# A change to a kernel

A Trainium2 kernel in raw Bass. Each change is traced through the code before it is run; then its result is given, and at the end why.

## The inputs

From the reference program:

~~~python
kernel_name = 'mk_flamingo_gated_d2_seqx_r8_715ac1'
~~~

The reference program's inputs, by name, type and shape:

~~~text
x: float32 [8, 128, 256]
ctx_2048: float32 [8, 128, 256]
g_xattn: float32 [2]
g_ffn: float32 [2]
L0_xattn_Wq: float32 [256, 256]
L0_xattn_bq: float32 [256]
L0_xattn_Wk: float32 [256, 256]
L0_xattn_bk: float32 [256]
L0_xattn_Wv: float32 [256, 256]
L0_xattn_bv: float32 [256]
L0_xattn_Wo: float32 [256, 256]
L0_xattn_bo: float32 [256]
L0_ffn_router_w: float32 [256, 8]
L0_ffn_gate_w: float32 [8, 256, 512]
L0_ffn_up_w: float32 [8, 256, 512]
L0_ffn_down_w: float32 [8, 512, 256]
L1_xattn_q_w: float32 [256, 256]
L1_xattn_q_b: float32 [256]
L1_xattn_k_w: float32 [256, 256]
L1_xattn_k_b: float32 [256]
L1_xattn_v_w: float32 [256, 256]
L1_xattn_v_b: float32 [256]
L1_xattn_k_img_w: float32 [256, 256]
L1_xattn_k_img_b: float32 [256]
L1_xattn_v_img_w: float32 [256, 256]
L1_xattn_v_img_b: float32 [256]
L1_xattn_o_w: float32 [256, 256]
L1_xattn_o_b: float32 [256]
L1_xattn_norm_q_w: float32 [256]
L1_xattn_norm_k_w: float32 [256]
L1_xattn_norm_k_img_w: float32 [256]
L1_ffn_ln1_w: float32 [256]
L1_ffn_ln2_w: float32 [256]
L1_ffn_wq: float32 [256, 2048]
L1_ffn_wk: float32 [256, 2048]
L1_ffn_wv: float32 [256, 2048]
L1_ffn_wo: float32 [2048, 256]
L1_ffn_gate_w: float32 [16, 256]
L1_ffn_eg_w: float32 [16, 176, 256]
L1_ffn_eu_w: float32 [16, 176, 256]
L1_ffn_ed_w: float32 [16, 256, 176]
L1_ffn_sg_w: float32 [352, 256]
L1_ffn_su_w: float32 [352, 256]
L1_ffn_sd_w: float32 [256, 352]
~~~

## The kernel

This version passes the check below. Parts that the changes do not touch are left out, as marked.

~~~python
from contextlib import ExitStack
import concourse.bass as bass
from concourse import mybir
F32 = mybir.dt.float32
F32R = mybir.dt.float32r
BF16 = mybir.dt.bfloat16
ALU = mybir.AluOpType
ACT = mybir.ActivationFunctionType
AX = mybir.AxisListType
B, S, D = 8, 128, 256
P = 128
T = B * S
C = D // P
# ... lines 14 to 18 left out
HALF = T // 2
# ... lines 20 to 25 left out
SJ = -(-SI // P)
J1 = SJ + E1 * I1 // P
VEC = ["bv0", "bo0", "bk1", "bv1", "bo1", "nk1"]
COL = ["bk0", "bq0", "bq1", "nq1", "ln1", "ln2"]
class Chain:
    def __init__(self, eng, sem):
        self.eng, self.sem, self.base, self.n = eng, sem, 0, 0
    def link(self, ins):
        self.n += 1
        ins.then_inc(self.sem, 1)
        self.eng.wait_ge(self.sem, self.base + self.n)
# ... lines 37 to 39 left out
def after(eng, sem, n):
    if isinstance(n, int) and n <= 0:
        return
    eng.wait_ge(sem, n)
def build(nc, ctx_d, x_d, wx_d, vec_d, col_d, gate_d, rw0_d, rw1_d, moe0_d, moe1_d, attn_d, attnv_d, out_d):
    stack = ExitStack()
    with stack:
# ... lines 47 to 50 left out
        PS = stack.enter_context(nc.psum_tensor("PS", [P, 8, 512], F32))
        X = sb("X", [P, B, D])
# ... lines 53 to 57 left out
        tg = sb("tg", [P, 4])
        ident = sb("ident", [P, P])
# ... lines 60 to 64 left out
        earlier = sb("earlier", [P, P])
# ... lines 66 to 74 left out
        cols = sb("cols", [P, len(COL), C])
# ... lines 76 to 157 left out
        hhh = [sb(f"hhh{i}", [P, HALF], F32R, f) for i in range(2)]
        hhl = [sb(f"hhl{i}", [P, HALF], F32R, f) for i in range(2)]
        yT = sb("yT", [P, C, T], where=f)
# ... lines 161 to 181 left out
        wh = [sb(f"wh{i}", [P, 3 * D], F32R, g) for i in range(2)]
        wl = [sb(f"wl{i}", [P, 3 * D], F32R, g) for i in range(2)]
# ... lines 184 to 189 left out
        gate_in, vec_in, late_in, out_done = sem("gate_in"), sem("vec_in"), sem("late_in"), sem("out_done")
# ... lines 191 to 210 left out
        class f1:
# ... lines 212 to 231 left out
            w_split = sem("f1_w_split")
            g_done = sem("f1_g_done")
            u_done = sem("f1_u_done")
            d_done = sem("f1_d_done")
# ... lines 236 to 239 left out
            lo_done = sem("f1_lo_done")
            y_out = sem("f1_y_out")
            yt_done = sem("f1_yt_done")
            tile_out = sem("f1_tile_out")
        xs = [Xs(0), Xs(1)]
        class Es:
# ... lines 246 to 252 left out
            y_out = [sem("e_y_out0"), sem("e_y_out1")]
            xt_done, xt_ready, g_done, u_done, silu_done = (sem("e_" + k) for k in ("xt_done", "xt_ready", "g_done", "u_done", "silu_done"))
            h_ready, ht_done, ht_ready, d_done, y_ready = (sem("e_" + k) for k in ("h_ready", "ht_done", "ht_ready", "d_done", "y_ready"))
# ... lines 256 to 269 left out
        def barrier(eng, k):
            eng.drain().then_inc(phase_end, 1)
            eng.wait_ge(phase_end, 5 * k)
        def fill(n, bank):
            for _ in range(n):
                nc.tensor.matmul(PS[:, bank, :], zeros[:, 0:P], zeros[:, :], start=True, stop=True)
        def three(pe, out, wh_, wl_, xh_, xl_, first, last, **kw):
            nc.tensor.matmul(out, wh_, xh_, start=first, stop=False, **kw)
            nc.tensor.matmul(out, wh_, xl_, start=False, stop=False, **kw)
            return nc.tensor.matmul(out, wl_, xh_, start=False, stop=last, **kw)
# ... lines 280 to 301 left out
        def head_product(pe, h, par, which, half, si, cs=range(C)):
# ... lines 303 to 481 left out
        def xattn_act(act, L):
# ... lines 483 to 486 left out
            def copy(name, b, dst, n):
                nc.scalar.activation(dst, turn(name, b)[:, 0:n], ACT.Copy).then_inc(s.act_free, 1)
# ... lines 489 to 575 left out
        EARLY, MOST, FIRST = B // 2, B - 2, 2
        POWERS = [("ln1", 0, EARLY), ("ln1", EARLY, B), ("ln2", 0, MOST), ("ln2", MOST, B), ("ln3", 0, FIRST), ("ln3", FIRST, B),
                  ("ln4", 0, B)]
        INPUTS = [(0, 2), (2, 4), (4, MOST), (MOST, MOST + 1), (MOST + 1, B)]
        def power(pool, norm, b0=0):
            use = [(n, a) for n, a, _ in POWERS].index((norm, b0))
            b1 = POWERS[use][2]
            pool.wait_ge(stats_done, 1 + use)
            nc.gpsimd.tensor_tensor(rstd[:, b0:b1], ms[:, b0:b1], mhalf[:, b0:b1], ALU.pow).then_inc(rstd_done, 1)
        def powered(dve, norm, b0=0):
            dve.wait_ge(rstd_done, 1 + [(n, a) for n, a, _ in POWERS].index((norm, b0)))
        def input_moments(ch, k):
            b0, b1 = INPUTS[k]
# ... lines 589 to 591 left out
            nc.vector.tensor_scalar(in_ms[:, b0:b1].unsqueeze(2), mv[:, b0:b1, 1:2], 1.0 + RMS_EPS, RMS_EPS * LN_EPS, ALU.mult, ALU.add).then_inc(in_stats, 1)
        def input_power(pool, k):
            b0, b1 = INPUTS[k]
            pool.wait_ge(in_stats, k + 1)
            nc.gpsimd.tensor_tensor(in_rstd[:, b0:b1], in_ms[:, b0:b1], mhalf[:, b0:b1], ALU.pow).then_inc(in_power_done, 1)
        def input_rows(eng, b):
            eng.wait_ge(in_power_done, 1 + [b0 <= b < b1 for b0, b1 in INPUTS].index(True))
            eng_ = nc.gpsimd if b < MOST else nc.vector
            eng_.tensor_scalar(FX[:, b, :], X[:, b, :], mv[:, b, 0:1], in_rstd[:, b:b + 1], ALU.subtract, ALU.mult).then_inc(n_done if b < MOST else n_last, 1)
        def input_high(act, b):
            act.wait_ge(xs[1].turn_done, turn_no[1]["F", b] + 1)
            for c in range(C):
                m = nc.scalar.activation(tTh[:, c, b * S:(b + 1) * S], turn_bank(1, "F", b)[:, c * P:(c + 1) * P], ACT.Copy, scale=col("ln1", c))
            m.then_inc(thi_done, 1)
        def input_low(dve, b):
            dve.wait_ge(thi_done, b + 1)
            for c in range(C):
                m = nc.vector.scalar_tensor_tensor(out=tTl[:, c, b * S:(b + 1) * S], in0=turn_bank(1, "F", b)[:, c * P:(c + 1) * P], scalar=col("ln1", c),
                                                   in1=tTh[:, c, b * S:(b + 1) * S].bitcast(F32), op0=ALU.mult, op1=ALU.subtract)
            m.then_inc(xs[1].dve_free, 1)
        def moments(ch, b0, b1):
            for b in range(b0, b1):
                i = nc.vector.bn_aggr(mv[:, b, :], st[:, b, :])
            ch.link(i)
            nc.vector.tensor_scalar(ms[:, b0:b1].unsqueeze(2), mv[:, b0:b1, 1:2], LN_EPS, None, ALU.add).then_inc(stats_done, 1)
        def ln_scale(out, src, b, eng=None):
            return (eng or nc.vector).tensor_scalar(out, src, mv[:, b, 0:1], rstd[:, b:b + 1], ALU.subtract, ALU.mult)
        def xattn_dve(dve, L, ch):
# ... lines 620 to 623 left out
            def values(b):
                nc.vector.tensor_tensor(m_.v17[:, b % 3, :, 0:XD], turn("V", b)[:, 0:D].rearrange("p (h d) -> p h d", d=XD),
                                        vec("bv0").rearrange("p (h d) -> p h d", d=XD), ALU.add).then_inc(s.dve_free, 1)
            def softmax(b, g):
# ... lines 628 to 630 left out
                ch.link(nc.vector.tensor_reduce(m8, sc, AX.X, ALU.max))
                nc.vector.tensor_tensor(m_.prob[b % 2][:, 8 * g:8 * g + 8, :], sc, m8.unsqueeze(2).broadcast_to([P, 8, S]), ALU.subtract).then_inc(s.sub_done, 1)
            def normalise(b):
                o = turn("cx", b).rearrange("p (h d) -> p h d", d=32)
                ch.link(nc.vector.reciprocal(m_.rden[:, :].unsqueeze(2), o[:, :, XD:XD + 1]))
                nc.vector.tensor_tensor(m_.cx[:, :, :], o[:, :, 0:XD], m_.rden[:, :].unsqueeze(2).broadcast_to([P, XH, XD]), ALU.mult).then_inc(s.dve_free, 1)
            def query_mean(b):
                nc.vector.tensor_scalar(q_mean[:, b:b + 1], turn("Q2", b)[:, 0:1], XD / D, XD * RMS_EPS, ALU.mult, ALU.add).then_inc(s.dve_free, 1)
            def output(b):
                o = turn("O", b)
                dve.wait_ge(s.res_done, b + 1)
                nc.vector.scalar_tensor_tensor(out=X[:, b, :], in0=o[:, 0:D], scalar=tg[:, L:L + 1], in1=X[:, b, :], op0=ALU.mult, op1=ALU.add).then_inc(s.dve_free, 1)
                dve.wait_ge(s.dve_free, reads_no[L]["O", b])
                stats = nc.vector.bn_stats(st[:, b, :], X[:, b, :])
                if L and b + 1 in [b1 for _, b1 in INPUTS]:
                    ch.link(stats)
                    input_moments(ch, [b1 for _, b1 in INPUTS].index(b + 1))
                elif L == 0 and b >= MOST - 1:
# ... lines 649 to 668 left out
            for n in steps():
# ... lines 670 to 681 left out
                if n == B:
                    nc.vector.tensor_scalar(ms[:, :].unsqueeze(2), mv[:, :, 1:2], LN_EPS, None, ALU.add).then_inc(stats_done, 1)
# ... lines 684 to 693 left out
        def xattn_pool(pool, L):
            s, m_ = xs[L], xbs[L]
            def normed(b):
# ... lines 697 to 699 left out
                ln_scale(m_.xn[b % 2][:, :], X[:, b, :], b, nc.gpsimd).then_inc(s.ln_done, 1)
            def residual(b):
                pool.wait_ge(s.bo_scaled, 1)
                pool.wait_ge(s.ln_done, b + 1)
                nc.gpsimd.tensor_tensor(X[:, b, :], X[:, b, :], vec(f"bo{L}"), ALU.add).then_inc(s.res_done, 1)
            def masked_keys(b):
# ... lines 706 to 709 left out
                for odd in range(2):
                    m = nc.gpsimd.tensor_scalar(m_.k2T[b % 2][:, :, odd, :], k, pair_rows[:, odd:odd + 1], None, ALU.mult)
# ... lines 712 to 743 left out
        def xattn_sp(sp):
# ... lines 745 to 753 left out
            sp.dma_start(cols[:, :, :].rearrange("p a c -> p (a c)"), col_d).then_inc(col_in, 16)
# ... lines 755 to 759 left out
            sp.dma_start(vecs[:, 2:, :].rearrange("p a d -> p (a d)"), vec_d[2 * D:].partition_broadcast(P)).then_inc(late_in, 16)
            sp.dma_start(WX[1][:, :, :], wx_d[1]).then_inc(wx_in[1], 16)
            for b in range(CTX, B):
                expert_weights(2 * (b - CTX))
                load(b)
                expert_weights(2 * (b - CTX) + 1)
            sp.wait_ge(Es.zeroed, 1)
# ... lines 767 to 782 stand in the diff
        def moe_pe(pe):
            s = f1
            pe.wait_ge(late_in, 48)
            def logits():
                pe.wait_ge(s.t_done, 2 * C)
                for c in range(C):
                    for g in range(4):
                        m = nc.tensor.matmul(PS[32 * g:32 * g + E1, 3, 0:2 * S], rw[:, c, E0:], tT[:, c, 2 * S * g:2 * S * (g + 1)], start=(c == 0), stop=(c == C - 1))
                m.then_inc(s.lgt_done, 1)
            def logits_back():
                pe.wait_ge(s.lgt_ready, 1)
                for k in range(2):
                    m = nc.tensor.transpose(PS[:, 3, (2 + k) * S:(3 + k) * S], lgT[:, k * S:(k + 1) * S], ident[:, :])
                m.then_inc(s.lg_done, 1)
            def square_sums(half):
                pe.wait_ge(s.sq_done, 2 * half + 2)
                for t in range(4):
                    b = 4 * half + t
                    for c in range(C):
                        m = nc.tensor.matmul(PS[:, 2 + half, t * S:(t + 1) * S], yT[:, c, b * S:(b + 1) * S], ones[:, :], start=(c == 0), stop=(c == C - 1))
                m.then_inc(s.sums_done, 1)
            def scale_rows(half):
                pe.wait_ge(s.scale_done, half + 1)
                for t in range(4):
                    b = 4 * half + t
                    m = nc.tensor.matmul(PS[:, 1 + half, t * S:(t + 1) * S], rstd[:, b:b + 1].broadcast_to([P, P]), ident[:, :], start=True, stop=True)
                m.then_inc(s.scale_rows, 1)
            def product(u, half, par, mat, opening=False):
                after(pe, (s.silu_done, s.a_done)[mat], u)
                t0 = half * HALF
                for c in range(C):
# ... lines 814 to 816 left out
                    m = three(pe, PS[:, mat, :], wh[par][:, w0:w0 + P], wl[par][:, w0:w0 + P],
                              tTh[:, c, t0:t0 + HALF], tTl[:, c, t0:t0 + HALF], c == 0, c == C - 1)
# ... lines 819 to 823 left out
            fill(4, 3)
            pe.wait_ge(s.w_split, 2)
            product(0, 0, 0, 0, True)
            product(0, 0, 0, 1)
            logits()
            pe.wait_ge(s.tlo, 2 * C)
            def down(u, half, par, split):
                pe.wait_ge(s.w_split, split)
                pe.wait_ge(s.lo_done, u + 1)
                for c in range(C):
# ... lines 834 to 839 stand in the diff
                    u = 2 * j + half
                    for mat in range(2):
                        if not (is_first(j) and half == 0):
# ... lines 843 to 849 stand in the diff
                if isinstance(j, int) and j == SJ - 1:
                    pe.wait_ge(s.cw_done, 1)
# ... lines 852 to 863 stand in the diff
                act.wait_ge(wo_done, AH + half)
                for c in range(C):
                    after(act, s.weighted, (2 * half + 1) * c)
                    nc.scalar.activation(yT[:, c, half * HALF:(half + 1) * HALF], acc(half, c), ACT.Square).then_inc(s.sq_done, 1)
            for half in range(2):
                for c in range(C):
                    act.wait_ge(s.t_done, C * half + c + 1)
                    nc.scalar.activation(tTh[:, c, half * HALF:(half + 1) * HALF], tT[:, c, half * HALF:(half + 1) * HALF], ACT.Copy).then_inc(s.thi, 1)
            def tile(j, par, cnt):
                for half in range(2):
                    if is_first(j) and half:
                        act.wait_ge(s.lg_out, 1)
                        nc.scalar.activation(pr[:, :, :], lg[:, :, :], ACT.Exp).then_inc(s.ex_done, 1)
                    u = 2 * j + half
                    act.wait_ge(s.g_done, u + 1)
                    after(act, s.a_done, u - 1)
                    nc.scalar.activation(act_s[half][:, :], PS[:, 0, :], ACT.Silu).then_inc(s.silu_done, 1)
# ... lines 881 to 886 stand in the diff
                if isinstance(j, int) and j == SJ - 1:
# ... lines 888 to 894 stand in the diff
                return x.unsqueeze(2).broadcast_to([P, B, E1])
            def unit(u, half, shared, loads=None):
                dve.wait_ge(s.u_done, u + 1)
                dve.wait_ge(s.silu_done, u + 1)
                if shared:
                    v.tensor_tensor(hh[half][:, :], act_s[half][:, :], PS[:, 1, :], ALU.mult).then_inc(s.h_done, 1)
                    dve.wait_ge(s.h_done, u + 1)
                    dve.sem_inc(s.a_done, 1)
                else:
                    v.tensor_tensor(act_s[half][:, :], act_s[half][:, :], PS[:, 1, :], ALU.mult).then_inc(s.a_done, 1)
# ... lines 905 to 907 left out
                    v.tensor_tensor(hh[half][:, :], act_s[half][:, :], cwb[par][:, half * HALF:(half + 1) * HALF], ALU.mult).then_inc(s.h_done, 1)
                dve.wait_ge(s.hi_done, u + 1)
                split_lo(hhl[half][:, :], hh[half][:, :], hhh[half][:, :]).then_inc(s.lo_done, 1)
            def logits():
# ... lines 912 to 914 left out
                ch.link(v.tensor_reduce(most, scores, AX.X, ALU.max))
                v.tensor_tensor(lg[:, :, :].rearrange("p (g k) e -> p g k e", k=2), scores, most.unsqueeze(3).broadcast_to([P, 4, 2, E1]), ALU.subtract).then_inc(s.lg_out, 1)
            def probabilities():
                dve.wait_ge(s.ex_done, 1)
                ch.link(v.tensor_reduce(red[:, :], pr[:, :, :], AX.X, ALU.add))
                ch.link(v.reciprocal(red[:, :], red[:, :]))
                ch.link(v.tensor_tensor(pr[:, :, :], pr[:, :, :], wide(red[:, :]), ALU.mult))
# ... lines 922 to 926 left out
            def chosen():
# ... lines 928 to 931 left out
                ch.link(v.tensor_tensor(wk[:, :, :], wk[:, :, :], pr[:, :, :], ALU.mult))
            def weights():
                ch.link(v.tensor_reduce(red[:, :], wk[:, :, :], AX.X, ALU.add))
                ch.link(v.reciprocal(red[:, :], red[:, :]))
                v.tensor_tensor(cw[:, :, :], wk[:, :, :], wide(red[:, :]), ALU.mult).then_inc(s.cw_done, 1)
            for half in range(2):
                dve.wait_ge(wo_done, AH + half)
                for k, c in enumerate((1, 0)):
                    after(dve, s.sq_done, (2 * half + 1) * k)
                    v.tensor_scalar(tT[:, c, half * HALF:(half + 1) * HALF], acc(half, c), col("ln2", c), None, ALU.mult).then_inc(s.weighted, 1)
            dve.wait_ge(s.weighted, 4)
            for half in range(2):
                dve.wait_ge(s.sums_done, half + 1)
                v.tensor_scalar(ms[:, 4 * half:4 * half + 4].unsqueeze(2), PS[:, 2 + half, :].rearrange("p (t s) -> p t s", s=S)[:, :, 0:1], 1.0 / D, RMS_EPS, ALU.mult, ALU.add).then_inc(s.ms_done, 1)
            for half in range(2):
                cols_ = slice(half * HALF, (half + 1) * HALF)
                dve.wait_ge(s.scale_rows, half + 1)
                for c in range(C):
                    v.tensor_tensor(tT[:, c, cols_], tT[:, c, cols_], PS[:, 1 + half, :], ALU.mult).then_inc(s.t_done, 1)
# ... lines 951 to 957 left out
            with dve.Fori(0, (J1 - SJ) // 2) as i:
                for k in range(4):
                    unit(4 * i + 2 * SJ + k, k % 2, False, (1 - k // 2, i + 1))
        def moe_pool(pool):
            s = f1
            def split(j, par, a0, a1, k):
                nc.gpsimd.tensor_copy(wh[par][:, a0:a1], wraw[par][:, a0:a1]).then_inc(s.w_split, 1)
                pool_wait(pool, s.w_split, 4 * j + k + 1)
                nc.gpsimd.tensor_tensor(wl[par][:, a0:a1], wraw[par][:, a0:a1], wh[par][:, a0:a1].bitcast(F32), ALU.subtract).then_inc(s.w_split, 1)
            def tile(j, par, cnt):
                pool_wait(pool, s.w_in[par], 16 * cnt + 16)
                early = isinstance(j, int) and j < 2
                if not early:
                    pool_wait(pool, s.u_done, 2 * j - 2)
                split(j, par, 0, 2 * D, 0)
                if not early:
                    pool_wait(pool, s.d_done, 2 * j - 2)
                split(j, par, 2 * D, 3 * D, 2)
            tile(0, 0, 0)
            for half in range(2):
                b0, b1 = half * EARLY, (half + 1) * EARLY
                pool.wait_ge(s.ms_done, half + 1)
                nc.gpsimd.tensor_tensor(rstd[:, b0:b1], ms[:, b0:b1], mhalf[:, b0:b1], ALU.pow).then_inc(s.scale_done, 1)
            loop_tiles(pool, tile, 1)
        def moe_sp(sp):
            s = f1
            def weights(j):
                after(sp, s.w_split, 4 * j - 4)
                sp.dma_start(wraw[j % 2][:, :], moe1_d[j]).then_inc(s.w_in[j % 2], 16)
            def token_weights(r):
                j, (e0, left) = r + SJ, divmod(r * P, I1)
                cut = min(I1 - left, P)
                after(sp, s.h_done, 2 * j - 2 if r > 1 else 0)
# ... lines 991 to 994 left out
                    sp.dma_start(cwb[j % 2][p0:p1, :], cw_d[e].partition_broadcast(p1 - p0)).then_inc(s.cw_in[j % 2], 16)
            for j in range(SJ + 2):
                weights(j)
            sp.wait_ge(s.cwt_ready, 2)
            sp.dma_start(cw_d, cwT[:, :]).then_inc(s.cw_out, 16)
            sp.wait_ge(s.cw_out, 16)
            for r in range(J1 - SJ):
# ... lines 1002 to 1019 stand in the diff
            pairs = (SLOTS - 5) // 2
            with eng.Fori(0, pairs) as i:
                body(2 * i + 3, 1, i)
                body(2 * i + 4, 0, i)
            for j in (SLOTS - 2, SLOTS - 1):
                body(j, j % 2, pairs)
        def is_last(j):
            return isinstance(j, int) and j == SLOTS - 1
        def is_first(j):
            return isinstance(j, int) and j == 0
        def tile_rows(d, j):
            return d.rearrange("(j p) n -> j p n", p=P)[bass.ds(j, 1), :, :].rearrange("a p n -> (a p) n")
        def ffn_pe(pe):
            s = Es
            pe.wait_ge(late_in, 48)
            fill(3, 0)
            for b in range(B):
                pe.wait_ge(s.n_done, b + 1)
                after(pe, s.t_free, b - 3)
                for c in range(C):
                    m = nc.tensor.transpose(PS[:, 4 + b % 4, c * P:(c + 1) * P], FX[:, b, c * P:(c + 1) * P], ident[:, :])
# ... lines 1041 to 1046 left out
            fill(8, 0)
# ... lines 1048 to 1056 left out
            fill(7, 0)
            pe.wait_ge(s.ctx_in, 16 * C)
            pe.wait_ge(wx_in[1], 16)
            for b in range(MOST):
                after(pe, s.kv_free, 2 * b - 6)
                keys_values(b)
            def columns(par, loads):
                pe.wait_ge(s.xs_in[par], 16 * loads)
                for c in range(C):
                    m = nc.tensor.transpose(PS[:, 5, c * P:(c + 1) * P], xs_s[par][:, c * P:(c + 1) * P], ident[:, :])
                m.then_inc(s.xt_done, 1)
            def up(e, par, mat, done):
# ... lines 1069 to 1071 left out
                m.then_inc(done, 1)
            def turn_hidden(j):
                pe.wait_ge(s.h_ready, j + 1)
                for k in range(I0 // P):
                    m = nc.tensor.transpose(PS[:, 4, k * P:(k + 1) * P], hs[:, k * P:(k + 1) * P], ident[:, :])
                m.then_inc(s.ht_done, 1)
            def down(j, par):
                e = pe.value_load(ex[0:1, bass.ds(j, 1)], min_val=0, max_val=E0 - 1)
                pe.wait_ge(s.ht_ready, j + 1)
                w = WE[:, bass.ds(e, 1), 2 * C * I0:EW].rearrange("p a (k n) -> p (a k) n", n=D)
                for k in range(I0 // P):
                    m = nc.tensor.matmul(PS[:, 6 + par, 0:D], hT[:, k, :], w[:, k, :], start=(k == 0), stop=(k == I0 // P - 1))
                m.then_inc(s.d_done, 1)
            def tile(j, par, i):
# ... lines 1086 to 1093 left out
                if not is_first(j):
                    down(j - 1, 1 - par)
# ... lines 1096 to 1098 left out
            fill(10, 0)
            columns(0, 1)
            fill(2, 0)
            slots(pe, tile)
            turn_hidden(SLOTS - 1)
            down(SLOTS - 1, (SLOTS - 1) % 2)
            for b in range(MOST, B):
                keys_values(b)
            for b in range(B):
                if b == MOST:
                    pe.wait_ge(s.kt_free, 3)
                    fill(15, 2)
                pe.wait_ge(s.k1_ready, 1 if b < MOST else 2)
                after(pe, s.kt_free, b - 3)
                for c in range(C):
                    m = nc.tensor.transpose(PS[:, b % 4, c * P:(c + 1) * P], K1[:, b, c * P:(c + 1) * P], ident[:, :])
                m.then_inc(s.kt_done, 1)
        def key_columns(act, b0, b1):
            for b in range(b0, b1):
                act.wait_ge(Es.kt_done, b + 1)
                nc.scalar.activation(K1[:, b, :], PS[:, b % 4, 0:D], ACT.Copy).then_inc(Es.kt_free, 1)
        def ffn_act(act):
            s = Es
            for b in range(B):
                act.wait_ge(s.t_done, b + 1)
                nc.scalar.activation(rT[:, :, b * S:(b + 1) * S], column_bank(b), ACT.Copy).then_inc(s.t_free, 1)
            act.wait_ge(s.lg_done, 1)
            nc.scalar.activation(rexp[:, :, :].rearrange("p b e -> p (b e)"), PS[:, 2, 0:B * E0], ACT.Exp, scale=-1.0).then_inc(s.ex_done, 1)
            def columns(j, par):
                act.wait_ge(s.xt_done, j + 1)
                nc.scalar.activation(xsT[par][:, :, :].rearrange("p c s -> p (c s)"), PS[:, 5, 0:D], ACT.Copy).then_inc(s.xt_ready, 1)
            def hidden_columns(j):
                act.wait_ge(s.ht_done, j + 1)
                nc.scalar.activation(hT[:, :, :].rearrange("p k s -> p (k s)"), PS[:, 4, :], ACT.Copy).then_inc(s.ht_ready, 1)
# ... lines 1133 to 1145 left out
        def normalise_keys(dve, b0, b1, group):
            dve.wait_ge(Es.krs_done, group)
            for b in range(b0, b1):
                i = nc.vector.scalar_tensor_tensor(out=K1[:, b, :], in0=K1[:, b, :], scalar=krs8[:, b:b + 1], in1=vec("nk1"), op0=ALU.mult, op1=ALU.mult)
            i.then_inc(Es.k1_ready, 1)
        def add_experts(dve, ch, b):
            dve.wait_ge(Es.gathered[b], 16)
            ch.link(nc.vector.scalar_tensor_tensor(out=X[:, b, :], in0=FX[:, b, :], scalar=rmax[:, b:b + 1], in1=X[:, b, :], op0=ALU.mult, op1=ALU.add))
            stats = nc.vector.bn_stats(st[:, b, :], X[:, b, :])
            if b in (FIRST - 1, B - 1):
                ch.link(stats)
        def ffn_dve(dve, ch):
            s, v = Es, nc.vector
            powered(dve, "ln2")
            for b in range(B):
                if b == MOST:
                    powered(dve, "ln2", MOST)
                ln_scale(FX[:, b, :], X[:, b, :], b).then_inc(s.n_done, 1)
# ... lines 1164 to 1169 left out
            ch.link(v.tensor_scalar(rexp[:, :, :], rexp[:, :, :], 1.0, None, ALU.add))
            ch.link(v.reciprocal(route[:, :, :], rexp[:, :, :]))
            ch.link(v.tensor_reduce(rmax[:, :], route[:, :, :], AX.X, ALU.max))
            ch.link(v.tensor_tensor(rexp[:, :, :], route[:, :, :], rmax[:, :].unsqueeze(2).broadcast_to([P, B, E0]), ALU.is_equal))
            ch.link(v.tensor_tensor(rexp[:, :, :], rexp[:, :, :], rank8[:, :].unsqueeze(1).broadcast_to([P, B, E0]), ALU.mult))
            ch.link(v.tensor_reduce(rfirst[:, :], rexp[:, :, :], AX.X, ALU.max))
# ... lines 1176 to 1178 left out
            ch.link(v.tensor_tensor(sums_to[0][:, 4:, :], tokens_hot, hot[:, 0:B, :], ALU.add))
            ch.link(v.tensor_tensor(sums_to[1][:, 4:, :], sums_to[0][:, 4:, :], sums_to[0][:, 2:B + 2, :], ALU.add))
            v.tensor_tensor(sums_to[2][:, 4:, :], sums_to[1][:, 4:, :], sums_to[1][:, 0:B, :], ALU.add).then_inc(s.sums_done, 1)
            ch.link(v.tensor_scalar(rmax[:, :], rmax[:, :], tg[:, 2:3], None, ALU.mult))
            dve.wait_ge(s.place_done, 1)
            ch.link(v.tensor_copy(place[:, :, :].rearrange("p b e -> p (b e)"), PS[:, 3, 0:(B + 1) * E0]))
            ch.link(v.tensor_scalar(starts[:, :], place[:, B, :], 1.0 / P, None, ALU.mult))
            ch.link(v.tensor_tensor(more_than[:, :, :], starts[:, :].unsqueeze(2).broadcast_to([P, E0, B]),
                                    expert_ids[:, :].unsqueeze(1).broadcast_to([P, E0, B]), ALU.is_gt))
            ch.link(v.tensor_reduce(tiles_of[:, :], more_than[:, :, :], AX.X, ALU.add))
            ch.link(v.tensor_tensor(more_than[:, :, :], upto[:, :, :], tiles_of[:, :].unsqueeze(1).broadcast_to([P, E0, E0]), ALU.mult))
# ... lines 1190 to 1201 left out
            def keys_values(b0, b1):
                for b in range(b0, b1):
                    dve.wait_ge(s.kv_done, b + 1)
                    v.tensor_tensor(K1[:, b, :], kv_bank(b)[:, 0:D], vec("bk1"), ALU.add).then_inc(s.kv_free, 1)
                    v.tensor_tensor(V1[:, b, :, 0:XD], kv_bank(b)[:, D:2 * D].rearrange("p (h d) -> p h d", d=XD),
                                    vec("bv1").rearrange("p (h d) -> p h d", d=XD), ALU.add).then_inc(s.kv_free, 1)
# ... lines 1208 to 1213 left out
            v.tensor_tensor(scaled_bq[:, :], cols[:, 2, :], cols[:, 3, :], ALU.mult).then_inc(bias_done, 1)
            v.tensor_scalar(vec("bo1"), vec("bo1"), tg[:, 1:2], None, ALU.mult).then_inc(xs[1].bo_scaled, 1)
# ... lines 1216 to 1218 left out
            def output_rows(j, par, stores):
                dve.wait_ge(s.d_done, j + 1)
                after(dve, s.y_out[par], 16 * stores)
                v.tensor_copy(y_s[par][:, :], PS[:, 6 + par, 0:D]).then_inc(s.y_ready, 1)
            def tile(j, par, i):
                dve.wait_ge(s.u_done, j + 1)
                dve.wait_ge(s.silu_done, j + 1)
                v.tensor_tensor(hs[:, :], gs[par][:, :], PS[:, 2 + par, :], ALU.mult).then_inc(s.h_ready, 1)
# ... lines 1227 to 1232 left out
        def ffn_pool(pool):
# ... lines 1234 to 1240 left out
            def keys_power(b0, b1, group):
                pool.wait_ge(s.kms_done, group)
                nc.gpsimd.tensor_tensor(krs8[:, b0:b1], kms8[:, b0:b1], mhalf[:, b0:b1], ALU.pow).then_inc(s.krs_done, 1)
            keys_power(0, MOST, 1)
            for par in range(2):
                pool.wait_ge(s.y_out[par], 16 * ((SLOTS + 1 - par) // 2))
# ... lines 1247 to 1252 left out
        def ffn_sp(sp):
# ... lines 1254 to 1256 left out
            def store(j, par):
                sp.wait_ge(s.y_ready, j + 1)
                sp.dma_start(tile_rows(ys_d, j), y_s[par][:, :]).then_inc(s.y_out[par], 16)
# ... lines 1260 to 1275 left out
        def attn_pe(pe):
# ... lines 1277 to 1331 left out
            def residual(b0, b1):
                pe.wait_ge(z_done, b1)
# ... lines 1334 to 1374 left out
        def attn_act(act):
            def copy(dst, half, r, si, done):
                act.wait_ge(ring_done, r + 1)
                nc.scalar.activation(dst[:, half * HALF:(half + 1) * HALF], PS[:, si % 4, :], ACT.Copy).then_inc(done, 1)
# ... lines 1379 to 1384 left out
            def values(k, place, r, si):
                act.wait_ge(ring_done, r + 1)
                nc.scalar.activation(v4[:, place:place + 2, 2 * k * S:(2 * k + 2) * S].rearrange("p s (t d) -> p s t d", d=AD),
                                     PS[:, si % 4, :].rearrange("p (t s d) -> p s t d", s=2, d=AD), ACT.Copy).then_inc(ring_act, 1)
            def head(h, place, last=False, makes_values=True):
                par, n, late = place % 2, 1 - place % 2, 2 if last else 0
                r, si = PRE_RING + h * PER_RING - late, PRE_RING - late
                at, vt = (2, 4) if last else (6, 10 if makes_values else 8)
                for half in range(2):
                    exps(h, half)
                    if not last:
# ... lines 1396 to 1413 left out
            with act.Fori(0, LOOPS) as i:
# ... lines 1415 to 1419 left out
        def attn_dve(dve, ch):
            v = nc.vector
            def keys(dst, half, r, si):
                dve.wait_ge(ring_done, r + 1)
                v.tensor_copy(dst[:, half * HALF:(half + 1) * HALF], PS[:, si % 4, :]).then_inc(ring_dve, 1)
            def low_part(h, half, si):
                dve.wait_ge(ahi_done, 2 * h + half + 1)
                cols = slice(half * HALF, (half + 1) * HALF)
                split_lo(oTl[:, cols], PS[:, si % 4, :], oTh[:, cols]).then_inc(ring_dve, 1)
            def mask(h, half, r, si, d):
                dve.wait_ge(ring_done, r + 1)
                part = sm[:, 4 * half:4 * half + 4, :]
                v.tensor_tensor(part, PS[:, si % 4, :].rearrange("p (t s) -> p t s", s=S),
                                causal[:, :].unsqueeze(1).broadcast_to([P, 4, S]), ALU.add).then_inc(ring_dve, 1)
                dve.wait_ge(ring_dve, d + 1)
                m4 = nmx[:, 4 * half:4 * half + 4]
                ch.link(v.tensor_reduce(m4, part, AX.X, ALU.max))
                v.tensor_scalar(m4, m4, -(AD ** -0.5), None, ALU.mult).then_inc(masked, 1)
            def norm(h, half):
# ... lines 1439 to 1442 left out
                v.tensor_tensor(part, part, r4.unsqueeze(2).broadcast_to([P, 4, S]), ALU.mult).then_inc(norm_done, 1)
            def head(h, par, last=False, with_values=True):
                n, late = 1 - par, 2 if last else 0
                r, si, d = PRE_RING + h * PER_RING - late, PRE_RING - late, PRE_RD + PER_R * h
                step, vt = (1, 4) if last else (2, 10 if with_values else 8)
# ... lines 1448 to 1451 left out
                if not last:
# ... lines 1453 to 1461 left out
            with dve.Fori(0, LOOPS) as i:
# ... lines 1463 to 1469 left out
        def attn_pool(pool):
            def split(h, par, dst, src, n, k):
# ... lines 1472 to 1474 left out
            def value_weights(m):
                pool_wait(pool, av_in, 16 * m + 16)
                if isinstance(m, int) and m == 1:
                    pool_wait(pool, ring_done, PRE_RING)
                elif not (isinstance(m, int) and m == 0):
# ... lines 1480 to 1483 left out
            def head(h, par, cnt, first=False, pair=None):
# ... lines 1485 to 1487 left out
                split(h, par, 0, 0, 2 * D, 0)
# ... lines 1489 to 1492 left out
                split(h, par, 2 * D, 2 * D, D, 2)
# ... lines 1494 to 1503 left out
            nc.gpsimd.affine_select(out=causal[:, :], in_=causal[:, :], compare_op=ALU.is_ge, fill=NEG, base=0,
# ... lines 1505 to 1507 left out
            for b in range(B):
                ln_scale(Z[:, b, :], X[:, b, :], b, nc.gpsimd).then_inc(z_done, 1)
            with pool.Fori(1, AH // 2 - 1) as i:
# ... lines 1511 to 1514 left out
        def attn_sp(sp):
            def load(par, src):
                sp.dma_start(araw[par][:, :], src).then_inc(aw_in[par], 16)
            def load_values(m):
                after(sp, av_split, 2 * m)
# ... lines 1520 to 1524 left out
            sp.wait_ge(Es.d_done, SLOTS)
# ... lines 1526 to 1529 left out
            with sp.Fori(1, AH // 2 - 1) as i:
# ... lines 1531 to 1534 left out
        def _(sp):
            for half in range(2):
                b0 = half * B // 2
                sp.dma_start(X[:, b0:b0 + B // 2, :], x_d[b0:b0 + B // 2].rearrange("b s d -> s b d")).then_inc(x_in[half], 16)
            sp.dma_start(gates[:, :], gate_d.partition_broadcast(P)).then_inc(gate_in, 16)
            xattn_sp(sp)
            barrier(sp, 1)
            ffn_sp(sp)
            attn_sp(sp)
            moe_sp(sp)
            for b in range(B):
                sp.wait_ge(f1.tile_out, b + 1)
                sp.dma_start(out_d[b], X[:, b, :]).then_inc(out_done, 16)
            sp.wait_ge(out_done, 16 * B)
        @block.gpsimd
        def _(pool):
            gp = nc.gpsimd
            gp.memset(ident[:, :], 0.0).then_inc(pool_chain, 1)
            for m in (head_rows, earlier, ones):
                gp.memset(m[:, :], 1.0).then_inc(pool_chain, 1)
            pool.wait_ge(pool_chain, 4)
            gp.affine_select(out=earlier[:, :], in_=earlier[:, :], compare_op=ALU.is_ge, fill=0.0, base=-1,
                             pattern=[[1, P]], channel_multiplier=-1).then_inc(pool_chain, 1)
            gp.affine_select(out=ident[:, :], in_=ident[:, :], compare_op=ALU.not_equal, fill=1.0, base=0,
                             pattern=[[-1, P]], channel_multiplier=1).then_inc(const_done, 1)
            gp.affine_select(out=head_rows[:, :], in_=head_rows[:, :], compare_op=ALU.is_ge, fill=0.0, base=0,
                             pattern=[[-XD, HT]], channel_multiplier=1).then_inc(const_done, 1)
            pool.wait_ge(const_done, 2)
            gp.affine_select(out=head_rows[:, :], in_=head_rows[:, :], compare_op=ALU.is_ge, fill=0.0, base=XD - 1,
# ... lines 1564 to 1572 left out
        def _(act):
            act.wait_ge(gate_in, 16)
            nc.scalar.activation(tg[:, :], gates[:, :], ACT.Tanh).then_inc(tg_done, 1)
            act.wait_ge(pairs_done, 1)
            xattn_act(act, 0)
            barrier(act, 1)
            ffn_act(act)
# ... lines 1580 to 1586 stand in the diff
            xattn_pe(pe, 0)
            barrier(pe, 1)
            ffn_pe(pe)
            xattn_pe(pe, 1)
            attn_pe(pe)
            moe_pe(pe)
        @block.vector
        def _(dve):
# ... lines 1595 to 1610 left out
            v.tensor_reduce(pair_rows[:, :], head_rows[:, :].rearrange("p (a k) -> p k a", k=2), AX.X, ALU.add).then_inc(pairs_done, 1)
            dve.wait_ge(x_in[0], 16)
            for b in range(EARLY):
                i = v.bn_stats(st[:, b, :], X[:, b, :])
# ... lines 1615 to 1617 left out
            for b in range(EARLY, B):
                i = v.bn_stats(st[:, b, :], X[:, b, :])
# ... lines 1620 to 1623 left out
            v.tensor_tensor(masked_bk[:, :, :], cols[:, 0, :].unsqueeze(2).broadcast_to([P, C, 2]), pair_rows[:, :].unsqueeze(1).broadcast_to([P, C, 2]), ALU.mult).then_inc(bias_done, 1)
            dve.wait_ge(vec_in, 16)
            dve.wait_ge(tg_done, 1)
            v.tensor_scalar(vec("bo0"), vec("bo0"), tg[:, 0:1], None, ALU.mult).then_inc(xs[0].bo_scaled, 1)
# ... lines 1628 to 1631 left out
            for b in range(B):
                add_experts(dve, ch, b)
                if b == FIRST - 1:
                    moments(ch, 0, FIRST)
                    normalise_keys(dve, MOST, B, 2)
                if b >= B - FIRST:
                    powered(dve, "ln3")
                    ln_scale(xb1.xn[b - B + FIRST][:, :], X[:, b - B + FIRST, :], b - B + FIRST).then_inc(xs[1].ln_done, 1)
            moments(ch, FIRST, B)
            xattn_dve(dve, 1, ch)
            attn_dve(dve, ch)
            s = f1
# ... lines 1644 to 1650 stand in the diff
    from concourse.bass_utils import run_bass_kernel_spmd
    a = {k: np.asarray(v) for k, v in inputs.items()}
    def columns(m):
        return m.reshape(C, P, -1).transpose(1, 0, 2)
    def cross(k, v, q, o):
        return columns(np.concatenate([m.T for m in (k, v, q, o)], axis=1))
    def expert_tiles(gate, up, down, J):
        pad = ((0, J * P - gate.shape[0]), (0, 0))
        g, u, d = (np.pad(m, pad) for m in (gate, up, down))
        cols = [m.reshape(J, P, C, P).transpose(0, 3, 2, 1).reshape(J, P, D) for m in (g, u)]
        return np.concatenate(cols + [d.reshape(J, P, D)], axis=2)
# ... lines 1662 to 1664 left out
    arrays = {
# ... lines 1666 to 1677 left out
        "moe1": np.concatenate([
            expert_tiles(a["L1_ffn_sg_w"], a["L1_ffn_su_w"], a["L1_ffn_sd_w"].T, SJ),
            expert_tiles(a["L1_ffn_eg_w"].reshape(-1, D), a["L1_ffn_eu_w"].reshape(-1, D),
                         a["L1_ffn_ed_w"].transpose(0, 2, 1).reshape(-1, D), J1 - SJ)]),
# ... lines 1682 to 1690 left out
~~~

## The check

Each version is built for the chip and then run in the instruction-level simulator with its race detector on. The run must end, and the outputs must be finite and agree with the reference within bounds. A version can fail by a data race, a semaphore race, a deadlock, NaN or inf, wrong values, a read of memory that it has not written, or a refusal by the build. The simulator fills memory that was never written with NaN and refuses most reads of bytes that still belong to an earlier tile.

## Change 1, to the kernel above

~~~diff
--- before.py
+++ after.py
@@ -767,16 +767,24 @@
             sp.dma_start(xs_d.rearrange("(j p) n -> p j n", p=P), zeros[:, 0:D].bitcast(F32).unsqueeze(1).broadcast_to([P, SLOTS, D])).then_inc(Es.zero_in, 16)
         def column_bank(b):
             return PS[:, 4 + b % 4, 0:D].rearrange("p (c s) -> p c s", c=C)
-        def loop_tiles(eng, body, j0=0):
+        def loop_tiles(eng, body, j0=0, last=0):
             for j in range(j0, SJ):
                 body(j, j % 2, j // 2)
-            with eng.Fori(0, (J1 - SJ) // 2) as i:
+            n = (J1 - SJ) // 2
+            with eng.Fori(0, n - last) as i:
                 body(2 * i + SJ, 1, i + 1)
                 body(2 * i + SJ + 1, 0, i + 2)
+            if last:
+                body(J1 - 2, 1, n)
+                body(J1 - 1, 0, n + 1)
         def is_shared(j):
             return isinstance(j, int) and j < SJ
         def acc(half, c):
             return PS[:, 4 + 2 * half + c, :]
+        def is_last_tile(j):
+            return isinstance(j, int) and j == J1 - 1
+        def row_bank(b):
+            return PS[:, 2 + b // 2, b % 2 * D:(b % 2 + 1) * D]
         def open_acc():
             for i in range(2 * C):
                 nc.tensor.matmul(PS[:, 4 + i, :], zeros[:, 0:P], zeros[:, :], start=True, stop=False, skip_group_check=True)
@@ -834,6 +842,18 @@
                     w0 = 2 * D + c * P
                     m = three(pe, acc(half, c), wh[par][:, w0:w0 + P], wl[par][:, w0:w0 + P], hhh[half][:, :], hhl[half][:, :], False, True, skip_group_check=True)
                 m.then_inc(s.d_done, 1)
+            def sums_in_rows(half):
+                pe.wait_ge(s.y_out, C * half + C)
+                for b in range(4 * half, 4 * half + 4):
+                    for c in range(C):
+                        nc.tensor.transpose(row_bank(b)[:, c * P:(c + 1) * P], yT[:, c, b * S:(b + 1) * S], ident[:, :])
+            def down_in_rows(u, half, par, split):
+                pe.wait_ge(s.w_split, split)
+                pe.wait_ge(s.lo_done, u + 1)
+                for t in range(4):
+                    cols = slice(t * S, (t + 1) * S)
+                    m = three(pe, row_bank(4 * half + t), hhh[half][:, cols], hhl[half][:, cols], wh[par][:, 2 * D:3 * D], wl[par][:, 2 * D:3 * D], False, True, skip_group_check=True)
+                    m.then_inc(s.yt_done, 1)
             def tile(j, par, cnt):
                 pe.wait_ge(s.w_split, 4 * j + 2)
                 for half in range(2):
@@ -843,7 +863,10 @@
                             product(u, half, par, mat)
                         if is_first(j) and half and mat == 0:
                             logits_back()
-                    if half:
+                    if half and is_last_tile(j):
+                        sums_in_rows(0)
+                        down_in_rows(u - 1, 0, par, 4 * j + 4)
+                    elif half:
                         down(u - 1, 0, par, 4 * j + 4)
                     elif not is_first(j):
                         down(u - 1, 1, 1 - par, 4 * j)
@@ -852,12 +875,9 @@
                     for b in range(B):
                         m = nc.tensor.transpose(PS[0:E1, 2 + b // 4, b % 4 * S:(b % 4 + 1) * S], cw[:, b, :], ident[:, :])
                     m.then_inc(s.ct_done, 1)
-            loop_tiles(pe, tile)
-            pe.wait_ge(s.lo_done, 2 * J1)
-            fill(5, 2)
-            rows_pe(pe, yT, s.y_out, s.yt_done, s.tile_out, 0, B // 2)
-            down(2 * J1 - 1, 1, (J1 - 1) % 2, 4 * J1)
-            rows_pe(pe, yT, s.y_out, s.yt_done, s.tile_out, B // 2)
+            loop_tiles(pe, tile, 0, 1)
+            sums_in_rows(1)
+            down_in_rows(2 * J1 - 1, 1, (J1 - 1) % 2, 4 * J1)
         def moe_act(act):
             s = f1
             for half in range(2):
@@ -881,6 +901,10 @@
                     if is_first(j) and half == 0:
                         act.wait_ge(s.lgt_done, 1)
                         nc.scalar.activation(lgT[:, :], PS[:, 3, 0:2 * S], ACT.Copy).then_inc(s.lgt_ready, 1)
+                    if is_last_tile(j):
+                        act.wait_ge(s.d_done, u - 1)
+                        for c in range(C):
+                            nc.scalar.activation(yT[:, c, half * HALF:(half + 1) * HALF], acc(half, c), ACT.Copy).then_inc(s.y_out, 1)
                     act.wait_ge(s.h_done, u + 1)
                     after(act, s.d_done, u - 1)
                     nc.scalar.activation(hhh[half][:, :], hh[half][:, :], ACT.Copy).then_inc(s.hi_done, 1)
@@ -888,7 +912,7 @@
                     act.wait_ge(s.ct_done, 1)
                     for half in range(2):
                         nc.scalar.activation(cwT[:, half * HALF:(half + 1) * HALF], PS[0:E1, 2 + half, :], ACT.Copy).then_inc(s.cwt_ready, 1)
-            loop_tiles(act, tile)
+            loop_tiles(act, tile, 0, 1)
         def moe_dve(dve, ch):
             s, v = f1, nc.vector
             def wide(x):
@@ -1002,18 +1026,6 @@
                 token_weights(r)
                 if r + SJ + 2 < J1:
                     weights(r + SJ + 2)
-        def rows_pe(pe, cols, out, done, free, b0=0, b1=B):
-            for b in range(b0, b1):
-                pe.wait_ge(out, C * (1 + b // (B // 2)))
-                after(pe, free, b - 3)
-                for c in range(C):
-                    m = nc.tensor.transpose(PS[:, b % 4, c * P:(c + 1) * P], cols[:, c, b * S:(b + 1) * S], ident[:, :])
-                m.then_inc(done, 1)
-        def acc_act(act, cols, acc_done, halves_done, out):
-            for half in range(2):
-                act.wait_ge(acc_done, halves_done[half])
-                for c in range(C):
-                    nc.scalar.activation(cols[:, c, half * HALF:(half + 1) * HALF], acc(half, c), ACT.Copy).then_inc(out, 1)
         def slots(eng, body):
             for j in range(3):
                 body(j, j % 2, (j - 3) // 2 if j % 2 else (j - 4) // 2)
@@ -1580,7 +1592,6 @@
             xattn_act(act, 1)
             attn_act(act)
             moe_act(act)
-            acc_act(act, yT, f1.d_done, (2 * J1 - 1, 2 * J1), f1.y_out)
         @block.tensor
         def _(pe):
             pe.wait_ge(const_done, 2)
@@ -1644,7 +1655,7 @@
             moe_dve(dve, ch)
             for b in range(B):
                 dve.wait_ge(s.yt_done, b + 1)
-                v.scalar_tensor_tensor(out=X[:, b, :], in0=PS[:, b % 4, 0:D], scalar=tg[:, 3:4], in1=X[:, b, :], op0=ALU.mult, op1=ALU.add).then_inc(s.tile_out, 1)
+                v.scalar_tensor_tensor(out=X[:, b, :], in0=row_bank(b), scalar=tg[:, 3:4], in1=X[:, b, :], op0=ALU.mult, op1=ALU.add).then_inc(s.tile_out, 1)
 def kernel(**inputs):
     import numpy as np
     import concourse.bacc as bacc
~~~

### Trace

1. The diff, in order.
 - `loop_tiles` gains `last`. With `last=1` the Fori runs one trip fewer, and tiles `J1-2` and `J1-1` are unrolled.
 - New `is_last_tile`, and `row_bank(b)` = bank `2 + b//2`, columns `b%2*256` onward, 256 wide.
 - New PE helpers. `sums_in_rows` waits on y_out, reads yT and writes banks 2-5. `down_in_rows` waits on w_split and lo_done and increments yt_done.
 - The PE tile takes the new route for the last tile, half 1. The tail loses the `lo_done` wait, `fill(5, 2)`, both `rows_pe` calls and the last `down`.
 - The ACT tile copies `acc` to yT inside the last tile.
 - ACT uses `loop_tiles(act, tile, 0, 1)`. `rows_pe`, `acc_act` and its call are removed.
 - The final DVE add reads `row_bank(b)` instead of bank `b % 4`.

2. Loop indices. Let n = (J1-SJ)/2. The old last trip, i = n-1, gave `body(J1-2, 1, n)` and `body(J1-1, 0, n+1)`. The unrolled calls give the same triples. Parity 1 for tile SJ means SJ is odd, so J1 is odd and `(J1 - 1) % 2` = 0, which matches the tail call. DVE and pool keep their own loops with the same unit numbers. This closes.

3. Does ACT copy the accumulators at the right time? `down` of unit v raises d_done to v+1.
 - Last tile, half 0: u = 2*J1-2, and the wait is d_done >= 2*J1-3. Unit 2*J1-4, half 0 of the tile before, is then complete, so banks 4 and 5 hold all of half 0 except the last tile.
 - Half 1: u = 2*J1-1, and the wait is d_done >= 2*J1-2. Unit 2*J1-3 comes from `down(u - 1, 1, 1 - par, 4 * j)` in the last tile's half 0, so banks 6 and 7 are complete likewise.
 
 The four copies bring y_out to 2 and then 4, matching `C * half + C`.

4. Could this deadlock? In half 0, PE issues the products of 2*J1-2 and then down(2*J1-3), which needs lo_done >= 2*J1-2 from earlier DVE work. In half 1 the gate product needs silu_done >= 2*J1-1. ACT raises that before its copy, which needs only d_done 2*J1-3, already reached. PE then waits for y_out 2 and lo_done 2*J1-1. The final unit needs g_done and u_done 2*J1, both issued before `sums_in_rows(0)`, and ACT waits for at most d_done 2*J1-2. Pool waits for at most d_done 2*(J1-1)-2. Nothing printed needs the d_done increments that were dropped. No cycle appears.

5. Who else holds the destination banks? Banks 2 and 3 last held the cw transposes, read by ACT under `cwt_ready`. PE's wait for y_out follows those ACT reads in program and semaphore order. `sums_in_rows(1)` writes banks 4 and 5, whose half-0 sums ACT has read by y_out 2, and it waits for 4. yT's earlier use as squares was consumed by `square_sums`, before the tiles. The bank reuse closes.

6. Orientation of the new product. `hhh[half][:, cols]` is 128 hidden rows by 128 tokens, stationary. `wh[par][:, 2 * D:3 * D]` is 128 hidden rows by 256 features, moving. The output is 128 tokens by 256 features, the shape of `row_bank`. `three` forms high-high, high-low and low-high. Both operands are F32R and the output is 1 KiB inside one 2 KiB bank. Legal and algebraically right.

7. Does accumulation land on the transposed sums? For bank 2 the writes are, in order:
 - transpose b=0, c=0, columns 0-127
 - transpose b=0, c=1, columns 128-255
 - transpose b=1, c=0, columns 256-383
 - transpose b=1, c=1, columns 384-511
 
 `nc.tensor.transpose(row_bank(b)[:, c * P:(c + 1) * P], ...)` passes no accumulation flag. It stands for a complete matmul on its own, which overwrites. These banks were written before (cw transposes, `square_sums`, `scale_rows`), so the transposes must overwrite rather than add, which for an fp32 one on set bits requires `first_mm`. The Trainium skill's PSUM page states that `first_mm` clears the written bits of the whole 2 KiB bank on the quadrants written, whatever columns the output names; packed transposes are fine there only because nothing accumulates on them.

8. Following the bits in bank 2. After the first transpose, columns 0-127 are set. The second clears the bank and sets 128-255. The third leaves only 256-383, the fourth only 384-511. Data in columns 0-383 is intact, but its bits are clear. `down_in_rows` then runs `three(..., False, True, skip_group_check=True)`, so its first matmul has start=False.
 - t=0, columns 0-255: all bits clear, so the hi*hi product overwrites the transposed sums. The next two matmuls add to that product.
 - t=1: columns 256-383 are overwritten and only 384-511 are added to.
 
 Batch 0 therefore keeps only the last tile's contribution in all 256 features; batch 1 loses the rest in its first 128. Bank 3 repeats this for b=2,3, and banks 4 and 5 for b=4..7.

9. Could something restore the bits? `skip_group_check=True` silences the group check and does not set bits. No matmul stands between the last transpose of a bank and its first product. `open_acc` opened banks 4-7 with one start per whole bank, and in 4 and 5 those bits are wiped by the new transposes. Were the transposes issued without the start flag, bits already set in banks 2 and 3 would make them add to old contents, so that reading does not rescue the values either. Every overwritten result stays finite.

10. The final reads. yt_done counts one per t, 8 in all, and DVE waits for b+1. At yt_done 1, DVE may read bank 2, columns 0-255, while PE writes t=1 into columns 256-511 of the same bank and quadrants. Nothing orders these: PE has no tile_out wait now. The old code gave each b its own bank with `after(pe, free, b - 3)`. The bytes are disjoint, but the Trainium skill's PSUM page counts a TensorE write beside a VectorE read in one bank and quadrant as a collision.

11. Is that overlap certain? Before b=0, DVE must finish unit 2*J1-1: two multiplies, the wait for ACT's `hi_done`, and `split_lo`. PE's half-0 products need only lo_done 2*J1-1, so they probably end first. For half 1, PE starts at lo_done 2*J1 while DVE works through b=0..3 before bank 4. The collision is possible rather than certain.

12. Ranking. The lost sums of step 8 occur on every schedule and remove most of the feed-forward sum from three quarters of the columns. The bank overlap of step 10 depends on timing, or on a detector that judges by ordering alone. Loop counts, handshakes and operand shapes close. The forecast is finite but wrong outputs, with a bank conflict as the second candidate.

Verdict before the run: it gives wrong values (chance of passing: 17 in 100).

### Result

The version failed with a data race.

~~~text
PsumBankConflict: PSUM bank conflict (core 0): DVE READ(PS) and the earlier PE WRITE(PS) both use PSUM bank 2, partitions 0-31, and nothing orders them: the earlier instruction is PE instruction #3611 and engine DVE is only synchronized with PE instructions through #3608.
Prior Instruction I-5384 :  PE Matmult out=[dt.float32@PS_set+1280:[[4096, 128], [1, 256]]] in=[dt.float32r@wh0_set+512:[[768, 128], [1, 256]], dt.float32r@hhl0_set+128:[[512, 128], [1, 128]]] start_tensor_calc=False stop_tensor_calc=True tile_size=(128, 128) tile_position=(0, 0)  update:S[f1_yt_done]++1
Current Instruction I-6669 : DVE TensorScalarPtr wait:S[f1_yt_done]>=1 out=[dt.float32@X_set:[[2048, 128], [1, 256]]] in=[dt.float32@PS_set+1024:[[4096, 128], [1, 256]], dt.float32@tg_set+3:[[4, 128], [1, 1]], dt.float32@X_set:[[2048, 128], [1, 256]]] op0=AluOpType.mult reverse0=False op1=AluOpType.add reverse1=False apply_transpose=False is_tensor_scalar_addr=False is_scalar_tensor_tensor=True is_tensor_tensor_scan=False negate_second_output=False  update:S[f1_tile_out]++1
~~~

## Trying a fix

Step 10 found this: PE #3611 is the last `t=1` product, in bank 2 from column 256, while DVE's `yt_done>=1` covers only #3608, the end of `t=0`. DVE needs both increments of a bank. Step 8's cleared bits need mending too, by one opening per bank.

~~~diff
--- before.py
+++ after.py
@@ -845,7 +845,9 @@
             def sums_in_rows(half):
                 pe.wait_ge(s.y_out, C * half + C)
+                for i in range(2):
+                    nc.tensor.matmul(PS[:, 2 + 2 * half + i, :], zeros[:, 0:P], zeros[:, :], start=True, stop=False, skip_group_check=True)
                 for b in range(4 * half, 4 * half + 4):
                     for c in range(C):
-                        nc.tensor.transpose(row_bank(b)[:, c * P:(c + 1) * P], yT[:, c, b * S:(b + 1) * S], ident[:, :])
+                        nc.tensor.matmul(row_bank(b)[:, c * P:(c + 1) * P], yT[:, c, b * S:(b + 1) * S], ident[:, :], start=False, stop=False, skip_group_check=True)
             def down_in_rows(u, half, par, split):
                 pe.wait_ge(s.w_split, split)
@@ -1655,5 +1657,5 @@
             moe_dve(dve, ch)
             for b in range(B):
-                dve.wait_ge(s.yt_done, b + 1)
+                dve.wait_ge(s.yt_done, b // 2 * 2 + 2)
                 v.scalar_tensor_tensor(out=X[:, b, :], in0=row_bank(b), scalar=tg[:, 3:4], in1=X[:, b, :], op0=ALU.mult, op1=ALU.add).then_inc(s.tile_out, 1)
 def kernel(**inputs):
~~~

The waits become 2, 2, 4, 4, 6, 6, 8, 8, so each bank is finished before DVE reads it, and 8 increments suffice. One zero product opens all 512 columns; the identity products and the last tile then add without clearing bits. The openers follow the same `y_out` wait as the transposes did. The remaining risk is an ordering fault in banks 4 and 5 that the stopped run may not have reached. Chance of passing: 83 in 100.

The patched version passed the check.

The run confirms that with both parts together the race is gone and the outputs agree; the patched version was not run on a chip. The wait cures the race: it gives up only the overlap of an even batch's add with the odd batch's products in the same bank. No run tested the new wait alone, with the transposes kept, so the loss in step 8 is not proven by a run.

## Why change 1 failed

A read of PSUM and another engine's write to the same bank and partitions must be ordered, one way or the other, even when their columns are disjoint. The rule is stated in the message and in the Trainium skill's PSUM page, which guards by bank × quadrant, not address. Before the change, `PS[:, b % 4, 0:D]` held one batch per bank, so one increment per batch covered it, and the `tile_out` wait guarded the bank's reuse.

On a chip the two accesses collide if they overlap in time, with error 1004 and mostly wrong data for the reader. Nothing in the failing code excludes the overlap. Not run.

The trace in hindsight. Step 10 reached the exact pair: "Nothing orders these: PE has no tile_out wait now." Step 11 then weighed durations, "they probably end first", and step 12 ranked the conflict second because it "depends on timing, or on a detector that judges by ordering alone". The check's text names a race detector, and it objects at the unordered read. The outputs are compared only after the run ends, so the race had to be met first.

Steps 7 to 9 name a second fault, which no run shows alone: the first run stopped at the race, and the patched version mends both at once. By the PSUM rule that step 7 cites it is likely real, if each transpose clears as a complete matmul does. The counts in steps 2 to 5 hold.

To carry over. When two results are packed into one PSUM bank, check that the reader's semaphore covers every TensorE write to that bank and quadrant that does not itself wait for the read, since disjoint columns do not help. Rank an unordered access found this way above wrong values that only the final comparison would reveal.
